# A change to a kernel

A Trainium2 kernel in raw Bass. Each change is traced through the code before it is run; then its result is given, and at the end why.

## The inputs

From the reference program:

~~~python
kernel_name = 'mk_lm_tower_d1_tok_ids4096_r4_4f096e'
~~~

The reference program's inputs, by name, type and shape:

~~~text
x: int32 [8, 512]
L0_tok_probs: float32 [8]
L0_tok_E_in: float32 [8, 50257, 32]
L0_tok_W_out: float32 [8, 1024, 32]
L0_attn_in_proj_w: float32 [1024, 4096]
L0_attn_conv_w: float32 [2048, 4]
L0_attn_conv_b: float32 [2048]
L0_attn_x_proj_w: float32 [96, 2048]
L0_attn_dt_proj_w: float32 [2048, 64]
L0_attn_dt_bias: float32 [2048]
L0_attn_A_log: float32 [2048, 16]
L0_attn_D_param: float32 [2048]
L0_attn_out_proj_w: float32 [1024, 2048]
L0_attn_dt_ln_w: float32 [64]
L0_attn_B_ln_w: float32 [16]
L0_attn_C_ln_w: float32 [16]
L0_ffn_W: float32 [1024, 1024]
L0_ffn_b: float32 [1024]
L0_ffn_A: float32 [64, 1024]
L0_ffn_B: float32 [1024, 64]
L0_ffn_gate_w: float32 [4, 1024]
L0_ffn_gate_b: float32 [4]
~~~

## The kernel

This version passes the check below. Parts that the changes do not touch are left out, as marked.

~~~python
from contextlib import ExitStack
import concourse.bass as bass
from concourse import mybir
ALU = mybir.AluOpType
ACT = mybir.ActivationFunctionType
AX = mybir.AxisListType
F32 = mybir.dt.float32
I32 = mybir.dt.int32
P = 128
TB = 4
GT = 4
EPS_LN = 1e-5
EPS_RMS = 1e-6
NEWTON = 3
ROOT_OPS = 2 + 4 * NEWTON
NORM_OPS = 4 + ROOT_OPS + 1
STEPS = 64
E1_AT = 0
E2_AT = (1, 4, 7, 14)
E3_AT = (3, 6, 9, 16)
L2_AT = 19
F_AT = 24
FL_AT = 24
ROUTE_T_AT = 27
X_AT = 34
XP_LAG = 4
BC_AT = 54
BCT_AT = 55
DT_AT = (10, 9, 9, 9)
DELTA_LAG = (2, 3, 3, 3)
GATHER_AT = 40
IN_TILES = ([(18 + k, 16 + k) for k in range(6)] + [(32, 22), (33, 23)] + [(X_AT + k, k) for k in range(16)]
            + [(50 + k, 24 + k) for k in range(8)])
IN_AT = {step: e for e, (step, tile) in enumerate(IN_TILES)}
EVAC_AT = [24 if step == 23 else step + 2 for step, tile in IN_TILES]
STREAM = sorted([(t, "O", t) for t in range(16)] + [(F_AT + t, "F", t) for t in range(8)]
                + [(step, "I", e) for e, (step, tile) in enumerate(IN_TILES)])
PLACE = {(kind, k): pos for pos, (step, kind, k) in enumerate(STREAM)}
def dt_tiles(s):
    g, i = s // 16, s % 16 - DT_AT[s // 16]
    return [i] if s >= 0 and 0 <= i < GT else []
def ge(eng, sem, value):
    if isinstance(value, int) and value <= 0:
        return
    eng.wait_ge(sem, value)
class It:
    def __init__(self, b, nb):
        known = isinstance(b, int)
        self.b = b
        self.scan = not known or 0 <= b < nb
        self.behind = not known or 1 <= b <= nb
        self.ahead = not known or b + 1 < nb
# ... lines 53 to 59 left out
    def w_slot(self, kind, k):
        return PLACE[kind, k] % 4
    def w_count(self, kind, k):
        pos = PLACE[kind, k]
        return self.w_base + sum(self.ahead if STREAM[p][1] == "I" else self.behind for p in range(pos % 4, pos, 4))
def build(nc, ids, ein, wout, probs_col, w_in, conv_w, conv_b, wx, dtw, dt_bias, a_log, d_par, ln_w,
          w_o, w_f, ag, bt, gate_b, out):
    NB, L, H = out.shape
    DT = conv_w.shape[1]
    KH = H // P
    R = dtw.shape[0]
    N = a_log.shape[2]
    E = wx.shape[2]
    LR = bt.shape[0] - 1
    NR = ag.shape[2] - LR
    GROUPS = DT // GT
    assert GROUPS * N == STEPS and L == TB * P
    h_dram = nc.dram_tensor("h_spill", (NB, L, H), F32, kind="Internal").ap()
    xc_dram = nc.dram_tensor("xc_spill", (NB, DT, P, L), F32, kind="Internal").ap()
    sz_dram = nc.dram_tensor("silu_z_spill", (NB, DT, P, L), F32, kind="Internal").ap()
    y_dram = nc.dram_tensor("y_spill", (NB, DT, P, L), F32, kind="Internal").ap()
    b_dram = nc.dram_tensor("b_rows", (NB, 1, N * L), F32, kind="Internal").ap()
    with ExitStack() as ctx:
        def sb(name, shape, dt=F32):
            return ctx.enter_context(nc.sbuf_tensor(name, shape, dt))
        def psum(name, shape):
            return ctx.enter_context(nc.psum_tensor(name, shape, F32))
        def sem(name):
            return ctx.enter_context(nc.semaphore(name))
# ... lines 89 to 109 left out
        dt_sb = sb("dt_sb", [P, 2, GT, L])
        u_sb = sb("u_sb", [P, 2, GT, L])
        sp_tmp = sb("sp_tmp", [P, 2, L])
# ... lines 113 to 146 left out
        hT_ps = psum("hT_ps", [P, 2, L])
        w_loaded = [sem(f"w_loaded{j}") for j in range(4)]
        w_used = [sem(f"w_used{j}") for j in range(4)]
        y_loaded = [sem(f"y_loaded{j}") for j in range(2)]
        y_stored = [sem(f"y_stored{j}") for j in range(2)]
        b_loaded = [sem(f"b_loaded{j}") for j in range(4)]
        u_loaded = [sem(f"u_loaded{j}") for j in range(2)]
        cz_stored = [sem(f"cz_stored{j}") for j in range(4)]
        z_stored = [sem(f"z_stored{j}") for j in range(4)]
        low_loaded = [sem(f"low_loaded{j}") for j in range(TB)]
        xcg_loaded, szg_loaded, dtw_loaded, idx_loaded, res_loaded = (
            sem(n) for n in ("xcg_loaded", "szg_loaded", "dtw_loaded", "idx_loaded", "res_loaded"))
        h_stored, out_stored, b_stored, consts = (sem(n) for n in ("h_stored", "out_stored", "b_stored", "consts"))
        hT_ready, back_mm, dt_mm, o_step, o_mm, l3_mm, fl_mm, rt_mm, f_mm, e1_mm, e2_mm, e3_mm, i_mm, xp_mm, bct_mm = (
            sem(n) for n in ("hT_ready", "back_mm", "dt_mm", "o_step", "o_mm", "l3_mm", "fl_mm", "rt_mm", "f_mm",
                             "e1_mm", "e2_mm", "e3_mm", "i_mm", "xp_mm", "bct_mm"))
        scan_done, stt_done, gate_done, o_added, f_added, conv_done, e2_norm, h2n_done, shifted, routed, bc_done, c_copied = (
            sem(n) for n in ("scan_done", "stt_done", "gate_done", "o_added", "f_added", "conv_done", "e2_norm",
                             "h2n_done", "shifted", "routed", "bc_done", "c_copied"))
        e_chain, l_chain, conv_chain, sh_chain, rt_chain, bc_chain = (
            sem(n) for n in ("e_chain", "l_chain", "conv_chain", "sh_chain", "rt_chain", "bc_chain"))
        setup_v, setup_a, setup_p = sem("setup_v"), sem("setup_a"), sem("setup_p")
        exp_done, e1_evac, e2_copied, e3_evac, l3_evac, i_evac, silu_done, dt_evac, sp_chain, sp_done, exp_scores, rt_evac, bct_evac = (
            sem(n) for n in ("exp_done", "e1_evac", "e2_copied", "e3_evac", "l3_evac", "i_evac", "silu_done",
                             "dt_evac", "sp_chain", "sp_done", "exp_scores", "rt_evac", "bct_evac"))
        mul_done, dtu_chain, dtu_done, yg_done = (sem(n) for n in ("mul_done", "dtu_chain", "dtu_done", "yg_done"))
        NCONST = 12
        block = ctx.enter_context(nc.Block())
        def run(eng, step, nb=NB):
            for b in (-1, 0):
                for s in range(STEPS):
                    step(It(b, nb), s)
            with eng.Fori(1, nb - 2) as b:
                for s in range(STEPS):
                    step(It(b, nb), s)
            for b in (nb - 2, nb - 1, nb):
                for s in range(STEPS if b < nb else F_AT + 11):
                    step(It(b, nb), s)
        @block.sync
        def _(sp):
            def load_w(it, kind, k, src):
                j = it.w_slot(kind, k)
                ge(sp, w_used[j], it.w_count(kind, k))
                sp.dma_start(w_ring[:, j, :], src).then_inc(w_loaded[j], 16)
            def step(it, s):
# ... lines 192 to 211 left out
                G = GROUPS * it.b + g
# ... lines 213 to 227 left out
                if n == 2 and (it.scan if g < 3 else it.ahead):
# ... lines 229 to 236 left out
                    sp.dma_start(u_sb[:, gi % 2, :, :], xc_dram[bass.ds(bn, 1), 4 * gi:4 * gi + 4, :, :]
                                  .rearrange("o i p t -> p (o i) t")).then_inc(u_loaded[gi % 2], 16)
                def load_szg(b, g, pair):
                    sp.wait_ge(z_stored[2 * pair], 16 * (4 * b + g + 1))
                    sp.wait_ge(z_stored[2 * pair + 1], 16 * (4 * b + g + 1))
                    sp.dma_start(szg[:, :, :], sz_dram[bass.ds(b, 1), 4 * g + 2 * pair:4 * g + 2 * pair + 2, :, :]
                                  .rearrange("o i p t -> p (o i) t")).then_inc(szg_loaded, 16)
# ... lines 244 to 252 left out
                if n == 2 and (it.scan if g else it.scan_before):
                    gp, by = (g - 1) % GROUPS, it.b if g else it.b - 1
                    sp.wait_ge(yg_done, 4 * (G - 1) + 2)
                    sp.nop(nofuse=True)
                    load_szg(by, gp, 1)
# ... lines 258 to 262 left out
            run(sp, step)
        @block.gpsimd
        def _(pool):
            nc.gpsimd.memset(zero_sb, 0.0).then_inc(setup_p, 1)
            pool.wait_ge(setup_p, 1)
            nc.gpsimd.affine_select(out=ident[:, :], in_=zero_sb, compare_op=ALU.not_equal, fill=1.0, base=0,
                                    pattern=[[-1, P]], channel_multiplier=1).then_inc(setup_p, 1)
            nc.gpsimd.memset(xm[:], 1.0).then_inc(setup_p, 1)
            def gather(bb, tb):
                if tb == 0:
                    pool.wait_ge(idx_loaded, 16 * (bb + 1))
                ge(pool, e2_mm, 4 * bb)
                if not isinstance(bb, int) or bb >= 3:
                    pool.wait_ge(f_mm, 2 * (bb - 2))
                pool.nop(nofuse=True)
                nc.gpsimd.indirect_dma_start(
                    out=low[:, tb, :], out_offset=None, in_=ein,
                    in_offset=bass.IndirectOffsetOnAxis(ap=idx[:, tb:tb + 1], axis=0)).then_inc(low_loaded[tb], 16)
            def delta(gn, p, i):
                base = 2 * (4 * gn + i)
                pool.wait_ge(dt_evac, 4 * gn + i + 1)
                pool.wait_ge(sp_done, 4 * gn + i + 1)
                pool.nop(nofuse=True)
                nc.gpsimd.tensor_scalar(dt_sb[:, p, i, :], dt_sb[:, p, i, :], 0.0, None, ALU.max).then_inc(dtu_chain, 1)
                pool.wait_ge(dtu_chain, base + 1)
                nc.gpsimd.tensor_tensor(dt_sb[:, p, i, :], dt_sb[:, p, i, :], sp_tmp[:, i % 2, :], ALU.add) \
                    .then_inc(dtu_chain, 1)
                pool.wait_ge(dtu_chain, base + 2)
                if i == 0:
                    pool.wait_ge(u_loaded[p], 8 * (gn - p) + 16)
                nc.gpsimd.tensor_tensor(u_sb[:, p, i, :], u_sb[:, p, i, :], dt_sb[:, p, i, :], ALU.mult) \
                    .then_inc(dtu_done, 1)
            def step(it, s):
                S, g, n = STEPS * it.b + s, s // 16, s % 16
                G = GROUPS * it.b + g
                if it.scan:
                    pool.wait_ge(b_loaded[s % 4], 16 * (16 * it.b + s // 4 + 1))
                    for i in range(GT):
                        if n == 0:
                            pool.wait_ge(dtu_done, 4 * G + i + 1)
                        ge(pool, scan_done, 4 * (S - 1) + i + 1)
                        nc.gpsimd.tensor_tensor(dBx[:, i, :], u_sb[:, g % 2, i, :], b_row[:, s % 4, :], ALU.mult) \
                            .then_inc(mul_done, 1)
                if n in (1, 3) and (it.scan if g else it.scan_before):
                    for k in range(2):
                        i = n - 1 + k
                        pool.wait_ge(gate_done, 4 * (G - 1) + i + 1)
                        if k == 0:
                            pool.wait_ge(szg_loaded, 16 * (2 * (G - 1) + n // 2 + 1))
                        nc.gpsimd.tensor_tensor(xcg[:, i, :], xcg[:, i, :], szg[:, k, :], ALU.mult).then_inc(yg_done, 1)
                if n >= 2 and (it.scan if g < 3 else it.ahead):
                    for i in dt_tiles(s - DELTA_LAG[g]):
                        delta(G + 1, (g + 1) % 2, i)
                if it.ahead2 and GATHER_AT <= s < GATHER_AT + 2 * TB and (s - GATHER_AT) % 2 == 0:
                    gather(it.b + 2, (s - GATHER_AT) // 2)
            for tb in range(TB):
                gather(0, tb)
            run(pool, step)
        @block.tensor
        def _(pe):
            pe.wait_ge(consts, 16 * NCONST)
            pe.wait_ge(setup_p, 3)
            def states_transposed(it, s, tb):
                S, G = STEPS * it.b + s, GROUPS * it.b + s // 16
                if tb == 0:
                    pe.wait_ge(scan_done, 4 * S + 4)
                if s % 16 == 0 and tb < 2:
                    ge(pe, gate_done, 4 * (G - 1) + tb + 3)
                ge(pe, stt_done, 4 * S + tb - 1)
                for i in range(GT):
                    mm = nc.tensor.transpose(hT_ps[:, tb % 2, i * P:(i + 1) * P],
                                             h_sb[:, s % 2, i, tb * P:(tb + 1) * P], ident[:, :])
                mm.then_inc(hT_ready, 1)
            def y_back(it, s, half):
                G = GROUPS * it.b + s // 16
                for i in (2 * half, 2 * half + 1):
                    if i == 0:
                        pe.wait_ge(stt_done, 4 * (STEPS * it.b + s))
                    elif i >= 2:
                        pe.wait_ge(gate_done, 4 * (G - 1) + i - 1)
                    for tb in range(TB):
                        mm = nc.tensor.transpose(hT_ps[:, i % 2, tb * P:(tb + 1) * P], y_acc[:, tb, i * P:(i + 1) * P],
                                                 ident[:, :])
                    mm.then_inc(back_mm, 1)
            def dt_raw(it, s, i):
                g, bb = s // 16, it.b + 1
                gn = GROUPS * it.b + g + 1
                if i == 0:
                    pe.wait_ge(dtw_loaded, 16 * (gn + 1))
                    if g == 0 and it.ahead:
                        pe.wait_ge(e3_evac, 4 * bb + 3)
# ... lines 354 to 362 left out
            def out_rows(it, s, m):
# ... lines 364 to 369 left out
                if kp == 0 and i == 0:
                    if half == 0 and tb == 0 and it.ahead_before:
                        pe.wait_ge(i_evac, 32 * (it.b + 1))
                    elif half == 1:
                        pe.wait_ge(o_added, 8 * bb + tb + 1)
                mm = nc.tensor.matmul(fill_ps[:, tb, :], y_in[:, p, i, tb * P:(tb + 1) * P],
                                      w_ring[:, j, i * L:(i + 1) * L], start=(kp == 0 and i == 0),
# ... lines 377 to 380 left out
                    pe.sem_inc(o_step, 1)
                    if kp == 7:
                        pe.sem_inc(o_mm, 1)
            def dense_rows(it, s, m):
                bb, t = it.b - 1, s - F_AT
                half, kp, i, tb = t // 4, t % 4, m // 4, m % 4
                j = it.w_slot("F", t)
                if m == 0:
                    pe.wait_ge(w_loaded[j], 16 * (it.w_count("F", t) + 1))
                    if t == 0:
                        pe.wait_ge(l3_evac, 4 * bb + 4)
                        if it.ahead:
                            pe.wait_ge(i_evac, 32 * (it.b + 1) + 6)
                if half == 1 and kp == 0 and i == 0:
                    pe.wait_ge(f_added, 8 * bb + tb + 1)
                mm = nc.tensor.matmul(fill_ps[:, tb, :], h2nT[:, 2 * kp + i, tb * P:(tb + 1) * P],
                                      w_ring[:, j, i * L:(i + 1) * L], start=(kp == 0 and i == 0), stop=False)
                if m == 7:
                    mm.then_inc(w_used[j], 1)
            def low_rank_rows(it, half):
                bb = it.b - 1
                pe.wait_ge(rt_evac, bb + 1)
                for tb in range(TB):
                    mm = nc.tensor.matmul(fill_ps[:, tb, :], xmT[:, tb * P:(tb + 1) * P], bt_sb[:, half * L:(half + 1) * L],
                                          start=False, stop=True)
                mm.then_inc(f_mm, 1)
            def in_rows(it, e, part):
                bb, j, bank = it.b + 1, it.w_slot("I", e), e % 4
                if part == 0:
                    pe.wait_ge(w_loaded[j], 16 * (it.w_count("I", e) + 1))
                    if e == 0:
                        pe.wait_ge(e3_evac, 4 * bb + 4)
                    if e < 4 and it.behind:
                        pe.wait_ge(o_added, 8 * it.b)
                    elif 6 <= e < 10 and it.behind:
                        pe.wait_ge(f_added, 8 * it.b)
                    else:
                        ge(pe, i_evac, 32 * bb + e - 3)
                for k in (2 * part, 2 * part + 1):
                    mm = nc.tensor.matmul(fill_ps[:, bank, :], w_ring[:, j, k * P:(k + 1) * P], hnT[:, k, :],
                                          start=(k == 0), stop=(k == KH - 1))
                if part == 3:
                    mm.then_inc(i_mm, 1)
                    pe.wait_ge(i_mm, 32 * bb + e + 1)
                    pe.sem_inc(w_used[j], 1)
            def fill(it, s, part):
                if it.behind and s < 16:
                    for m in (2 * part, 2 * part + 1):
                        out_rows(it, s, m)
                if it.behind and F_AT <= s < F_AT + 8:
                    for m in (2 * part, 2 * part + 1):
                        dense_rows(it, s, m)
                if it.ahead and s in IN_AT:
                    in_rows(it, IN_AT[s], part)
            def before(it, s):
# ... lines 436 to 444 left out
                if it.behind and s == ROUTE_T_AT:
                    pe.wait_ge(routed, bb + 1)
                    for tb in range(TB):
                        mm = nc.tensor.transpose(x_ps[0:LR + 1, tb * P:(tb + 1) * P], xm[:, tb, :], ident[:, :])
# ... lines 449 to 469 left out
                if it.ahead and s == BCT_AT:
                    pe.wait_ge(bc_done, bb + 1)
                    ge(pe, dt_evac, 16 * it.b + 16)
                    for tb in range(TB):
                        mm = nc.tensor.transpose(m_ps[0:R + N, tb * P:(tb + 1) * P], bcn[:, tb, 0:R + N], ident[:, :])
                    mm.then_inc(bct_mm, 1)
            def after(it, s):
# ... lines 477 to 479 left out
                if it.behind and L2_AT <= s < L2_AT + TB:
                    tb = s - L2_AT
                    pe.wait_ge(h2n_done, 4 * bb + tb + 1)
                    if tb:
                        pe.wait_ge(l3_evac, 4 * bb + tb)
                    elif it.ahead:
                        pe.wait_ge(e3_evac, 4 * (it.b + 1) + 4)
                    else:
                        pe.wait_ge(rt_evac, bb)
                        pe.wait_ge(dt_evac, min(16 * it.b + 8, 16 * NB))
                    for k in range(KH):
                        mm = nc.tensor.transpose((m_ps if k < 4 else x_ps)[:, (k % 4) * P:(k % 4 + 1) * P],
# ... lines 492 to 494 left out
                if it.ahead and s in E2_AT:
# ... lines 496 to 500 left out
                    if tb == 3 and it.scan:
                        pe.wait_ge(dt_evac, 16 * it.b + 8)
                    for half, bank in enumerate((m_ps, x_ps)):
                        for k in range(2):
# ... lines 505 to 507 left out
                if it.ahead and s in E3_AT:
                    tb = E3_AT.index(s)
                    pe.wait_ge(e2_norm, 4 * bb + tb + 1)
                    pe.wait_ge(e2_copied, 4 * bb + tb + 1)
                    for k in range(KH):
                        mm = nc.tensor.transpose((m_ps if k < 4 else x_ps)[:, (k % 4) * P:(k % 4 + 1) * P],
                                                 hn[:, k * P:(k + 1) * P], ident[:, :])
                    mm.then_inc(e3_mm, 1)
            def step(it, s):
                before(it, s)
                back = s % 16 == 0 and (it.scan if s else it.scan_before)
# ... lines 519 to 533 left out
        def _(dve):
            dve.wait_ge(consts, 16 * NCONST)
            dve.wait_ge(setup_a, 1)
            nc.vector.tensor_scalar(a_sb[:], a_sb[:], -1.0, None, ALU.mult).then_inc(setup_v, 1)
            def linked(chain, at, ins):
                ins.then_inc(chain, 1)
                dve.wait_ge(chain, at)
            def accumulate(it, s, tb):
                S, n = STEPS * it.b + s - 1, (s - 1) % 16
                dve.wait_ge(hT_ready, 4 * S + tb + 1)
                if n == 0:
                    nc.vector.tensor_scalar(y_acc[:, tb, :], hT_ps[:, tb % 2, :], c_now[:, tb, n:n + 1], None, ALU.mult) \
                        .then_inc(stt_done, 1)
                else:
                    dve.wait_ge(stt_done, 4 * (S - 1) + tb + 1)
                    nc.vector.scalar_tensor_tensor(out=y_acc[:, tb, :], in0=hT_ps[:, tb % 2, :],
                                                   scalar=c_now[:, tb, n:n + 1], in1=y_acc[:, tb, :],
                                                   op0=ALU.mult, op1=ALU.add).then_inc(stt_done, 1)
            def gate(it, s, i):
                G = GROUPS * it.b + s // 16 - 1
                gp = (s // 16 - 1) % GROUPS
                dve.wait_ge(back_mm, 4 * G + i + 1)
                if i == 0:
                    dve.wait_ge(xcg_loaded, 16 * (G + 1))
                nc.vector.scalar_tensor_tensor(out=xcg[:, i, :], in0=xcg[:, i, :], scalar=d_sb[:, 4 * gp + i:4 * gp + i + 1],
                                               in1=hT_ps[:, i % 2, :], op0=ALU.mult, op1=ALU.add).then_inc(gate_done, 1)
            def inverse_root(v, y, tmp, chain, at):
                linked(chain, at + 1, nc.vector.tensor_scalar(tmp.bitcast(I32), v.bitcast(I32), 1, None,
                                                              ALU.arith_shift_right))
                linked(chain, at + 2, nc.vector.tensor_scalar(y.bitcast(I32), tmp.bitcast(I32), -1.0, float(0x5F3759DF),
                                                              ALU.mult, ALU.add))
                for k in range(NEWTON):
                    linked(chain, at + 4 * k + 3, nc.vector.tensor_tensor(tmp, y, y, ALU.mult))
                    linked(chain, at + 4 * k + 4, nc.vector.tensor_tensor(tmp, tmp, v, ALU.mult))
                    linked(chain, at + 4 * k + 5, nc.vector.tensor_scalar(tmp, tmp, -0.5, 1.5, ALU.mult, ALU.add))
                    linked(chain, at + 4 * k + 6, nc.vector.tensor_tensor(y, y, tmp, ALU.mult))
            def layernorm(src0, src1, dst, chain, base, last):
                linked(chain, base + 1, nc.vector.bn_stats(stats[:, 0, :], src0))
                linked(chain, base + 2, nc.vector.bn_stats(stats[:, 1, :], src1))
                dve.nop(nofuse=True)
                linked(chain, base + 3, nc.vector.bn_aggr(mv[:, :], stats[:, :, :].rearrange("p a b -> p (a b)")))
                linked(chain, base + 4, nc.vector.tensor_scalar(mv[:, 1:2], mv[:, 1:2], EPS_LN, None, ALU.add))
                inverse_root(mv[:, 1:2], rstd[:, :], rtmp[:, 0:1], chain, base + 4)
                nc.vector.tensor_scalar(dst[:, 0:L], src0, mv[:, 0:1], rstd[:, 0:1], ALU.subtract, ALU.mult) \
                    .then_inc(chain, 1)
                nc.vector.tensor_scalar(dst[:, L:2 * L], src1, mv[:, 0:1], rstd[:, 0:1], ALU.subtract, ALU.mult) \
                    .then_inc(last, 1)
                dve.wait_ge(chain, base + NORM_OPS)
            def embed_norm(it, tb):
                bb = it.b + 1
                dve.wait_ge(e2_mm, 4 * bb + tb + 1)
                ge(dve, e3_mm, 4 * bb + tb)
                ge(dve, e2_norm, 4 * bb + tb)
                layernorm(m_ps[:, :], x_ps[:, :], hn, e_chain, NORM_OPS * (4 * bb + tb), e2_norm)
            def second_stats(it, half, blocks):
                bb = it.b - 1
                dve.wait_ge(o_added, 8 * bb + 4 * half + 4)
                for tb in blocks:
                    nc.vector.bn_stats(stats2[:, tb, half, :], res[:, tb, half * L:(half + 1) * L]).then_inc(l_chain, 1)
            def second_moments(it):
                base = (3 * TB + 1 + ROOT_OPS) * (it.b - 1)
                dve.wait_ge(l_chain, base + 2 * TB)
                for tb in range(TB):
                    dve.nop(nofuse=True)
                    nc.vector.bn_aggr(mv2[:, tb, :], stats2[:, tb, :, :].rearrange("p a b -> p (a b)")).then_inc(l_chain, 1)
                dve.wait_ge(l_chain, base + 3 * TB)
                linked(l_chain, base + 3 * TB + 1, nc.vector.tensor_scalar(mv2[:, :, 1], mv2[:, :, 1], EPS_LN, None, ALU.add))
                inverse_root(mv2[:, :, 1], rstd2[:, :], rtmp[:, 0:TB], l_chain, base + 3 * TB + 1)
            def second_norm(it, tb):
                bb = it.b - 1
                if tb:
                    dve.wait_ge(l3_mm, 4 * bb + tb)
                else:
                    dve.wait_ge(h_stored, 16 * 4 * min(it.b + 2, NB) if isinstance(it.b, int) else 64 * (it.b + 2))
                nc.vector.tensor_scalar(h_row[:, :], res[:, tb, :], mv2[:, tb, 0:1], rstd2[:, tb:tb + 1],
                                        ALU.subtract, ALU.mult).then_inc(h2n_done, 1)
            def add_rows(it, half, done, mm):
                bb = it.b - 1
                dve.wait_ge(mm, 2 * bb + half + 1)
                if half == 0:
                    dve.wait_ge(res_loaded, 16 * (bb + 1))
                for tb in range(TB):
                    nc.vector.tensor_tensor(res[:, tb, half * L:(half + 1) * L], res[:, tb, half * L:(half + 1) * L],
                                            fill_ps[:, tb, :], ALU.add).then_inc(done, 1)
            def conv(it, e):
                bb, base = it.b + 1, 4 * (16 * (it.b + 1) + e)
                c = cz[:, e % 4, :]
                x = xin[:, e % 2, :]
                ge(dve, cz_stored[e % 4], 16 * (4 * bb + e // 4))
                ge(dve, xp_mm, 16 * bb + e - 3)
                if e == 0 and it.behind:
                    dve.wait_ge(out_stored, 16 * it.b)
                nc.vector.memset(x[:, 0:3], 0.0).then_inc(conv_chain, 1)
                dve.wait_ge(conv_chain, base + 1)
                dve.wait_ge(i_evac, 32 * bb + IN_AT[X_AT + e] + 1)
                linked(conv_chain, base + 2, nc.vector.tensor_scalar(c, x[:, 0:L], cw_sb[:, e, 0:1], cb_sb[:, e:e + 1],
                                                                     ALU.mult, ALU.add))
                for k in (1, 2):
                    linked(conv_chain, base + 2 + k, nc.vector.scalar_tensor_tensor(
                        out=c, in0=x[:, k:k + L], scalar=cw_sb[:, e, k:k + 1], in1=c, op0=ALU.mult, op1=ALU.add))
                nc.vector.scalar_tensor_tensor(out=c, in0=x[:, 3:3 + L], scalar=cw_sb[:, e, 3:4], in1=c,
                                               op0=ALU.mult, op1=ALU.add).then_inc(conv_done, 1)
            def scores(it):
                bb, base = it.b - 1, 2 * (it.b - 1)
                x = x_ps[:, 0:TB * (LR + NR)].rearrange("p (b c) -> p b c", b=TB)
                dve.wait_ge(fl_mm, bb + 1)
                linked(sh_chain, base + 1, nc.vector.tensor_tensor(route[:, 0, :, :], x[:, :, LR:LR + NR], gb_sb[:, :, :],
                                                                   ALU.add))
                linked(sh_chain, base + 2, nc.vector.tensor_reduce(route1[:, 0, :], route[:, 0, :, :], AX.X, ALU.max))
                nc.vector.tensor_tensor(route[:, 0, :, :], route[:, 0, :, :],
                                        route1[:, 0, :].unsqueeze(2).to_broadcast([P, TB, NR]), ALU.subtract) \
                    .then_inc(shifted, 1)
            def choose(it):
                bb, base = it.b - 1, 10 * (it.b - 1)
                x = x_ps[:, 0:TB * (LR + NR)].rearrange("p (b c) -> p b c", b=TB)
                ex, pr, mk = route[:, 1, :, :], route[:, 0, :, :], route[:, 2, :, :]
                total, top, inv = route1[:, 1, :], route1[:, 2, :], route1[:, 3, :]
                at = [base]
                def then(ins):
                    at[0] += 1
                    linked(rt_chain, at[0], ins)
                dve.wait_ge(exp_scores, bb + 1)
                then(nc.vector.tensor_reduce(total, ex, AX.X, ALU.add))
                then(nc.vector.reciprocal(inv, total))
                then(nc.vector.tensor_tensor(pr, ex, inv.unsqueeze(2).to_broadcast([P, TB, NR]), ALU.mult))
                then(nc.vector.tensor_reduce(top, pr, AX.X, ALU.max))
                then(nc.vector.reciprocal(inv, top))
                then(nc.vector.tensor_tensor(mk[:, :, 0], top, inv, ALU.mult))
                then(nc.vector.tensor_tensor(ex, pr, top.unsqueeze(2).to_broadcast([P, TB, NR]), ALU.is_lt))
                for r in range(1, NR):
                    then(nc.vector.tensor_tensor(mk[:, :, r], mk[:, :, r - 1], ex[:, :, r - 1], ALU.mult))
                if it.ahead_before:
                    dve.wait_ge(i_mm, 32 * (it.b + 1))
                else:
                    dve.wait_ge(rt_mm, bb)
                lo = 0
                for r, hi in enumerate((8, 16, 32, 64)):
                    ins = nc.vector.tensor_tensor(xm[:, :, lo:hi], x[:, :, lo:hi],
                                                  mk[:, :, r:r + 1].to_broadcast([P, TB, hi - lo]), ALU.mult)
                    lo = hi
                ins.then_inc(routed, 1)
            def project_norms(it):
                bb, base = it.b + 1, (5 + ROOT_OPS) * (it.b + 1)
# ... lines 677 to 694 left out
                nc.vector.tensor_tensor(bcn[:, :, :], sq, lnw_sb[:, :].unsqueeze(1).to_broadcast([P, TB, E]), ALU.mult) \
                    .then_inc(bc_done, 1)
            def step(it, s):
                S, n = STEPS * it.b + s, s % 16
                last = it.scan if s else it.scan_before
                for i in range(GT):
                    if it.scan:
                        dve.wait_ge(exp_done, 4 * S + i + 1)
                        dve.wait_ge(mul_done, 4 * S + i + 1)
                        if i == 0:
                            ge(dve, hT_ready, 4 * (S - 1))
                        nc.vector.tensor_tensor_scan(h_sb[:, s % 2, i, :], dA[:, i, :], dBx[:, i, :], 0.0,
                                                     ALU.mult, ALU.add).then_inc(scan_done, 1)
                    if last:
                        accumulate(it, s, i)
# ... lines 710 to 714 left out
                if it.behind and s in (8, 16):
                    add_rows(it, s // 8 - 1, o_added, o_mm)
                if it.behind and 9 <= s < 9 + TB:
                    second_stats(it, 0, (s - 9,))
                if it.behind and s in (17, 18):
                    second_stats(it, 1, (2 * (s - 17), 2 * (s - 17) + 1))
                if it.behind and s == 18:
                    second_moments(it)
                if it.behind and L2_AT <= s < L2_AT + TB:
                    second_norm(it, s - L2_AT)
                if it.behind and s == FL_AT + 1:
                    scores(it)
                if it.behind and s == FL_AT + 2:
                    choose(it)
                if it.behind and s == F_AT + 4:
                    add_rows(it, 0, f_added, f_mm)
                if it.ahead and s - 2 in E2_AT:
                    embed_norm(it, E2_AT.index(s - 2))
                if it.ahead and 0 <= s - 2 - X_AT < 16:
                    conv(it, s - 2 - X_AT)
                if it.ahead and s == BC_AT:
                    project_norms(it)
                if s == 0 and it.scan:
                    if it.scan_before:
                        dve.wait_ge(stt_done, 4 * S)
                    dve.wait_ge(bc_done, it.b + 1)
                    nc.vector.tensor_copy(c_now[:, :, :], bcn[:, :, R + N:E]).then_inc(c_copied, 1)
                    dve.wait_ge(c_copied, it.b + 1)
            run(dve, step)
        @block.scalar
        def _(act):
            act.wait_ge(consts, 16 * NCONST)
            nc.scalar.activation(a_sb[:], a_sb[:], ACT.Exp).then_inc(setup_a, 1)
            act.wait_ge(setup_v, 1)
            def softplus_parts(gn, g, i):
                p, base, tmp = (g + 1) % 2, 2 * (4 * gn + i), sp_tmp[:, i % 2, :]
                ct = 4 * ((g + 1) % GROUPS) + i
                act.wait_ge(dt_mm, 4 * gn + i + 1)
                nc.scalar.activation(dt_sb[:, p, i, :], m_ps[:, :], ACT.Identity, bias=dtb_sb[:, ct:ct + 1]) \
                    .then_inc(dt_evac, 1)
                act.wait_ge(dt_evac, 4 * gn + i + 1)
                ge(act, dtu_done, 4 * gn + i - 1)
                nc.scalar.activation(tmp, dt_sb[:, p, i, :], ACT.Abs).then_inc(sp_chain, 1)
                act.wait_ge(sp_chain, base + 1)
                nc.scalar.activation(tmp, tmp, ACT.Exp, scale=-1.0).then_inc(sp_chain, 1)
                act.wait_ge(sp_chain, base + 2)
                nc.scalar.activation(tmp, tmp, ACT.Ln, bias=1.0).then_inc(sp_done, 1)
            def b_broadcast(b, s):
                S, n, j = STEPS * b + s, s % 16, s % 4
                if s == 0:
                    act.wait_ge(b_stored, 16 * (b + 1))
                ge(act, mul_done, 4 * (S - 3))
                act.dma_start(b_row[:, j, :], b_dram[bass.ds(b, 1), 0, n * L:(n + 1) * L].to_broadcast([P, L])) \
                    .then_inc(b_loaded[j], 16)
            def step(it, s):
                S, g, n = STEPS * it.b + s, s // 16, s % 16
                G = GROUPS * it.b + g
                if it.scan:
                    for i in range(GT):
                        if n == 0:
                            act.wait_ge(dtu_done, 4 * G + i + 1)
                        ge(act, scan_done, 4 * (S - 1) + i + 1)
                        nc.scalar.activation(dA[:, i, :], dt_sb[:, g % 2, i, :], ACT.Exp,
                                             scale=a_sb[:, 4 * g + i, n:n + 1]).then_inc(exp_done, 1)
                if it.behind and L2_AT + 2 <= s < L2_AT + 2 + TB:
                    tb, bb = s - L2_AT - 2, it.b - 1
                    act.wait_ge(l3_mm, 4 * bb + tb + 1)
                    for k, bank in enumerate((m_ps, x_ps)):
                        ins = nc.scalar.activation(h2nT[:, 4 * k:4 * k + 4, tb * P:(tb + 1) * P],
                                                   bank[:, :].rearrange("p (k t) -> p k t", k=4), ACT.Copy)
                    ins.then_inc(l3_evac, 1)
                if it.ahead and s - 2 in E3_AT:
                    tb, bb = E3_AT.index(s - 2), it.b + 1
                    act.wait_ge(e3_mm, 4 * bb + tb + 1)
                    if tb == 0 and it.ahead_before:
                        act.wait_ge(i_mm, 32 * (it.b + 1))
                    for k, bank in enumerate((m_ps, x_ps)):
                        ins = nc.scalar.activation(hnT[:, 4 * k:4 * k + 4, tb * P:(tb + 1) * P],
                                                   bank[:, :].rearrange("p (k t) -> p k t", k=4), ACT.Copy)
# ... lines 794 to 815 left out
                if n in (2, 4) and (it.scan if g else it.scan_before):
                    gp, p = (g - 1) % GROUPS, n // 2 - 1
                    by = it.b if g else it.b - 1
                    act.wait_ge(yg_done, 4 * (G - 1) + 2 * p + 2)
                    act.dma_start(y_dram[bass.ds(by, 1), 4 * gp + 2 * p:4 * gp + 2 * p + 2, :, :]
                                  .rearrange("o i p t -> p (o i) t"), xcg[:, 2 * p:2 * p + 2, :]) \
                        .then_inc(y_stored[p], 16)
                if it.behind and s == FL_AT + 2:
                    act.wait_ge(shifted, bb + 1)
                    nc.scalar.activation(route[:, 1, :, :], route[:, 0, :, :], ACT.Exp).then_inc(exp_scores, 1)
                if it.behind and s == F_AT + 9:
                    act.wait_ge(f_added, 8 * bb + 8)
                    act.dma_start(out[bass.ds(bb, 1), :, :].rearrange("o (b p) h -> p (o b) h", p=P), res[:, :, :]) \
                        .then_inc(out_stored, 16)
                bb = it.b + 1
                if it.ahead and s == E1_AT + 1:
                    act.wait_ge(e1_mm, bb + 1)
                    for k in range(2):
                        for half, bank in enumerate((m_ps, x_ps)):
                            ins = nc.scalar.activation(lowT[:, 2 * half:2 * half + 2, k, :],
                                                       bank[:, :].rearrange("p (b k t) -> p b k t", b=2, k=2)[:, :, k, :],
                                                       ACT.Copy, scale=pc_sb[:, k:k + 1])
                    ins.then_inc(e1_evac, 1)
                if it.ahead and s - 3 in E2_AT:
                    tb = E2_AT.index(s - 3)
                    act.wait_ge(e2_norm, 4 * bb + tb + 1)
                    ge(act, h_stored, 16 * (4 * bb + tb))
                    if tb == 0:
                        ge(act, bc_done, bb)
                    for k, bank in enumerate((m_ps, x_ps)):
                        ins = nc.scalar.activation(h_row[:, k * L:(k + 1) * L], bank[:, :], ACT.Copy)
                    ins.then_inc(e2_copied, 1)
                    act.wait_ge(e2_copied, 4 * bb + tb + 1)
                    act.dma_start(h_dram[bass.ds(bb, 1), tb * P:(tb + 1) * P, :].rearrange("o p h -> (o p) h"), h_row[:, :]) \
                        .then_inc(h_stored, 16)
                for e in (e for e in range(2 * DT) if it.ahead and EVAC_AT[e] == s):
                    c = IN_TILES[e][1]
                    act.wait_ge(i_mm, 32 * bb + e + 1)
                    if c < 16:
                        ge(act, conv_done, 16 * bb + c - 1)
                        if c < 2 and it.behind:
                            act.wait_ge(out_stored, 16 * it.b)
                        nc.scalar.activation(xin[:, c % 2, 3:3 + L], fill_ps[:, e % 4, :], ACT.Copy).then_inc(i_evac, 1)
                    else:
                        z = c - 16
                        ge(act, z_stored[z % 4], 16 * (4 * bb + z // 4))
                        if z < 4 and it.behind:
                            act.wait_ge(o_mm, 2 * it.b)
                        nc.scalar.activation(z_st[:, z % 4, :], fill_ps[:, e % 4, :], ACT.Silu).then_inc(i_evac, 1)
                        act.wait_ge(i_evac, 32 * bb + e + 1)
                        act.dma_start(sz_dram[bass.ds(bb, 1), z, :, :].rearrange("o p t -> (o p) t"), z_st[:, z % 4, :]) \
                            .then_inc(z_stored[z % 4], 16)
                if it.ahead and 0 <= s - 3 - X_AT < 16:
                    c = s - 3 - X_AT
                    act.wait_ge(conv_done, 16 * bb + c + 1)
                    nc.scalar.activation(cz[:, c % 4, :], cz[:, c % 4, :], ACT.Silu).then_inc(silu_done, 1)
                    act.wait_ge(silu_done, 16 * bb + c + 1)
# ... lines 873 to 876 left out
def kernel(**inputs):
# ... lines 878 to 905 left out
    for name, v in laid.items():
        arrays[name] = _np.ascontiguousarray(v)
        args.append(nc.dram_tensor(name, v.shape, _mybir.dt.from_np(v.dtype), kind="ExternalInput").ap())
    out = nc.dram_tensor("out", (8, 512, h), _mybir.dt.from_np(_np.dtype("float32")), kind="ExternalOutput").ap()
# ... lines 910 to 913 left out
~~~

## The check

Each version is built for the chip and then run in the instruction-level simulator with its race detector on. The run must end, and the outputs must be finite and agree with the reference within bounds. A version can fail by a data race, a semaphore race, a deadlock, NaN or inf, wrong values, a read of memory that it has not written, or a refusal by the build. The simulator fills memory that was never written with NaN and refuses most reads of bytes that still belong to an earlier tile. The race detector takes semaphore waits and drains, with what follows from them, as order. Queue order serves between TensorE's matmuls and transposes, except in the row-tile case below; on another engine it does not order a compute instruction's write after an earlier compute instruction's read, whatever the distance. It also counts as data races, when nothing orders them, two engines on one PSUM bank and 32-partition quadrant, reads included; two matmuls from different row tiles of one tiling mode into one bank and quadrant; and two Pool instructions in which different Q7 cores both read or both write the same 16 partitions, the cores being counted from each operand's start partition. A wait on an engine's compute instruction covers its earlier compute instructions. Most reads of SBUF or PSUM bytes last written under another tensor's name are refused, padding included.

## Change 1, to the kernel above

~~~diff
--- before.py
+++ after.py
@@ -17,7 +17,8 @@
 STEPS = 64
 E1_AT = 0
 E2_AT = (1, 4, 7, 14)
-E3_AT = (3, 6, 9, 16)
+E_NORM_AT = (3, 6, 9, 15)
+E3_AT = (3, 6, 9, 15)
 L2_AT = 19
 F_AT = 24
 FL_AT = 24
@@ -27,10 +28,9 @@
 BC_AT = 54
 BCT_AT = 55
 DT_AT = (10, 9, 9, 9)
-DELTA_LAG = (2, 3, 3, 3)
 GATHER_AT = 40
-IN_TILES = ([(18 + k, 16 + k) for k in range(6)] + [(32, 22), (33, 23)] + [(X_AT + k, k) for k in range(16)]
-            + [(50 + k, 24 + k) for k in range(8)])
+IN_TILES = ([(17 + k, 16 + k) for k in range(7)] + [(32, 23), (33, 24)] + [(X_AT + k, k) for k in range(16)]
+            + [(step, 25 + k) for k, step in enumerate((50, 51, 52, 53, 55, 57, 59))])
 IN_AT = {step: e for e, (step, tile) in enumerate(IN_TILES)}
 EVAC_AT = [24 if step == 23 else step + 2 for step, tile in IN_TILES]
 STREAM = sorted([(t, "O", t) for t in range(16)] + [(F_AT + t, "F", t) for t in range(8)]
@@ -160,16 +160,16 @@
         hT_ready, back_mm, dt_mm, o_step, o_mm, l3_mm, fl_mm, rt_mm, f_mm, e1_mm, e2_mm, e3_mm, i_mm, xp_mm, bct_mm = (
             sem(n) for n in ("hT_ready", "back_mm", "dt_mm", "o_step", "o_mm", "l3_mm", "fl_mm", "rt_mm", "f_mm",
                              "e1_mm", "e2_mm", "e3_mm", "i_mm", "xp_mm", "bct_mm"))
-        scan_done, stt_done, gate_done, o_added, f_added, conv_done, e2_norm, h2n_done, shifted, routed, bc_done, c_copied = (
+        scan_done, stt_done, gate_done, o_added, f_added, conv_done, e2_norm, h2n_done, shifted, routed, bc_done, c_copied, dt_done = (
             sem(n) for n in ("scan_done", "stt_done", "gate_done", "o_added", "f_added", "conv_done", "e2_norm",
-                             "h2n_done", "shifted", "routed", "bc_done", "c_copied"))
+                             "h2n_done", "shifted", "routed", "bc_done", "c_copied", "dt_done"))
         e_chain, l_chain, conv_chain, sh_chain, rt_chain, bc_chain = (
             sem(n) for n in ("e_chain", "l_chain", "conv_chain", "sh_chain", "rt_chain", "bc_chain"))
         setup_v, setup_a, setup_p = sem("setup_v"), sem("setup_a"), sem("setup_p")
         exp_done, e1_evac, e2_copied, e3_evac, l3_evac, i_evac, silu_done, dt_evac, sp_chain, sp_done, exp_scores, rt_evac, bct_evac = (
             sem(n) for n in ("exp_done", "e1_evac", "e2_copied", "e3_evac", "l3_evac", "i_evac", "silu_done",
                              "dt_evac", "sp_chain", "sp_done", "exp_scores", "rt_evac", "bct_evac"))
-        mul_done, dtu_chain, dtu_done, yg_done = (sem(n) for n in ("mul_done", "dtu_chain", "dtu_done", "yg_done"))
+        mul_done, dtu_done, yg_done = (sem(n) for n in ("mul_done", "dtu_done", "yg_done"))
         NCONST = 12
         block = ctx.enter_context(nc.Block())
         def run(eng, step, nb=NB):
@@ -279,15 +279,7 @@
                     out=low[:, tb, :], out_offset=None, in_=ein,
                     in_offset=bass.IndirectOffsetOnAxis(ap=idx[:, tb:tb + 1], axis=0)).then_inc(low_loaded[tb], 16)
             def delta(gn, p, i):
-                base = 2 * (4 * gn + i)
-                pool.wait_ge(dt_evac, 4 * gn + i + 1)
-                pool.wait_ge(sp_done, 4 * gn + i + 1)
-                pool.nop(nofuse=True)
-                nc.gpsimd.tensor_scalar(dt_sb[:, p, i, :], dt_sb[:, p, i, :], 0.0, None, ALU.max).then_inc(dtu_chain, 1)
-                pool.wait_ge(dtu_chain, base + 1)
-                nc.gpsimd.tensor_tensor(dt_sb[:, p, i, :], dt_sb[:, p, i, :], sp_tmp[:, i % 2, :], ALU.add) \
-                    .then_inc(dtu_chain, 1)
-                pool.wait_ge(dtu_chain, base + 2)
+                pool.wait_ge(dt_done, 4 * gn + i + 1)
                 if i == 0:
                     pool.wait_ge(u_loaded[p], 8 * (gn - p) + 16)
                 nc.gpsimd.tensor_tensor(u_sb[:, p, i, :], u_sb[:, p, i, :], dt_sb[:, p, i, :], ALU.mult) \
@@ -310,9 +302,8 @@
                         if k == 0:
                             pool.wait_ge(szg_loaded, 16 * (2 * (G - 1) + n // 2 + 1))
                         nc.gpsimd.tensor_tensor(xcg[:, i, :], xcg[:, i, :], szg[:, k, :], ALU.mult).then_inc(yg_done, 1)
-                if n >= 2 and (it.scan if g < 3 else it.ahead):
-                    for i in dt_tiles(s - DELTA_LAG[g]):
-                        delta(G + 1, (g + 1) % 2, i)
+                if n >= 12 and (it.scan if g < 3 else it.ahead):
+                    delta(G + 1, (g + 1) % 2, n - 12)
                 if it.ahead2 and GATHER_AT <= s < GATHER_AT + 2 * TB and (s - GATHER_AT) % 2 == 0:
                     gather(it.b + 2, (s - GATHER_AT) // 2)
             for tb in range(TB):
@@ -390,7 +381,7 @@
                     if t == 0:
                         pe.wait_ge(l3_evac, 4 * bb + 4)
                         if it.ahead:
-                            pe.wait_ge(i_evac, 32 * (it.b + 1) + 6)
+                            pe.wait_ge(i_evac, 32 * (it.b + 1) + 7)
                 if half == 1 and kp == 0 and i == 0:
                     pe.wait_ge(f_added, 8 * bb + tb + 1)
                 mm = nc.tensor.matmul(fill_ps[:, tb, :], h2nT[:, 2 * kp + i, tb * P:(tb + 1) * P],
@@ -412,7 +403,7 @@
                         pe.wait_ge(e3_evac, 4 * bb + 4)
                     if e < 4 and it.behind:
                         pe.wait_ge(o_added, 8 * it.b)
-                    elif 6 <= e < 10 and it.behind:
+                    elif 7 <= e < 11 and it.behind:
                         pe.wait_ge(f_added, 8 * it.b)
                     else:
                         ge(pe, i_evac, 32 * bb + e - 3)
@@ -579,6 +570,13 @@
                 nc.vector.tensor_scalar(dst[:, L:2 * L], src1, mv[:, 0:1], rstd[:, 0:1], ALU.subtract, ALU.mult) \
                     .then_inc(last, 1)
                 dve.wait_ge(chain, base + NORM_OPS)
+            def softplus_sum(gn, p, pair):
+                dve.wait_ge(dt_evac, 4 * gn + 2 * pair + 2)
+                dve.wait_ge(sp_done, 2 * gn + pair + 1)
+                for k in range(2):
+                    raw = dt_sb[:, p, 2 * pair + k, :]
+                    nc.vector.scalar_tensor_tensor(out=raw, in0=raw, scalar=0.0, in1=sp_tmp[:, k, :],
+                                                   op0=ALU.max, op1=ALU.add).then_inc(dt_done, 1)
             def embed_norm(it, tb):
                 bb = it.b + 1
                 dve.wait_ge(e2_mm, 4 * bb + tb + 1)
@@ -728,8 +726,12 @@
                     choose(it)
                 if it.behind and s == F_AT + 4:
                     add_rows(it, 0, f_added, f_mm)
-                if it.ahead and s - 2 in E2_AT:
-                    embed_norm(it, E2_AT.index(s - 2))
+                if it.ahead and s in E_NORM_AT:
+                    embed_norm(it, E_NORM_AT.index(s))
+                if n >= 2 and (it.scan if s // 16 < 3 else it.ahead):
+                    for i in dt_tiles(s - 2):
+                        if i % 2:
+                            softplus_sum(GROUPS * it.b + s // 16 + 1, (s // 16 + 1) % 2, i // 2)
                 if it.ahead and 0 <= s - 2 - X_AT < 16:
                     conv(it, s - 2 - X_AT)
                 if it.ahead and s == BC_AT:
@@ -753,12 +755,13 @@
                 nc.scalar.activation(dt_sb[:, p, i, :], m_ps[:, :], ACT.Identity, bias=dtb_sb[:, ct:ct + 1]) \
                     .then_inc(dt_evac, 1)
                 act.wait_ge(dt_evac, 4 * gn + i + 1)
-                ge(act, dtu_done, 4 * gn + i - 1)
+                ge(act, dt_done, 4 * gn + 2 * (i // 2))
                 nc.scalar.activation(tmp, dt_sb[:, p, i, :], ACT.Abs).then_inc(sp_chain, 1)
                 act.wait_ge(sp_chain, base + 1)
                 nc.scalar.activation(tmp, tmp, ACT.Exp, scale=-1.0).then_inc(sp_chain, 1)
-                act.wait_ge(sp_chain, base + 2)
-                nc.scalar.activation(tmp, tmp, ACT.Ln, bias=1.0).then_inc(sp_done, 1)
+                if i % 2:
+                    act.wait_ge(sp_chain, base + 2)
+                    nc.scalar.activation(sp_tmp[:, :, :], sp_tmp[:, :, :], ACT.Ln, bias=1.0).then_inc(sp_done, 1)
             def b_broadcast(b, s):
                 S, n, j = STEPS * b + s, s % 16, s % 4
                 if s == 0:
@@ -772,7 +775,7 @@
                 if it.scan:
                     for i in range(GT):
                         if n == 0:
-                            act.wait_ge(dtu_done, 4 * G + i + 1)
+                            act.wait_ge(dt_done, 4 * G + i + 1)
                         ge(act, scan_done, 4 * (S - 1) + i + 1)
                         nc.scalar.activation(dA[:, i, :], dt_sb[:, g % 2, i, :], ACT.Exp,
                                              scale=a_sb[:, 4 * g + i, n:n + 1]).then_inc(exp_done, 1)
@@ -836,8 +839,8 @@
                                                        bank[:, :].rearrange("p (b k t) -> p b k t", b=2, k=2)[:, :, k, :],
                                                        ACT.Copy, scale=pc_sb[:, k:k + 1])
                     ins.then_inc(e1_evac, 1)
-                if it.ahead and s - 3 in E2_AT:
-                    tb = E2_AT.index(s - 3)
+                if it.ahead and s - 1 in E_NORM_AT:
+                    tb = E_NORM_AT.index(s - 1)
                     act.wait_ge(e2_norm, 4 * bb + tb + 1)
                     ge(act, h_stored, 16 * (4 * bb + tb))
                     if tb == 0:
~~~

### Trace

1. Hunks in diff order.
- Constants: `E_NORM_AT` is new and `E3_AT[3]` goes 16→15. `DELTA_LAG` goes. `IN_TILES` is reordered, which shifts `IN_AT`, `EVAC_AT`, `STREAM`, the `w_ring` slots and the `fill_ps` banks.
- Semaphores: `dt_done` is added, `dtu_chain` dropped.
- Pool `delta`: the max and the add go; it waits `dt_done`, then multiplies `u_sb` by `dt_sb`.
- Pool `step`: `delta` now runs at n = 12..15 with i = n-12.
- PE `dense_rows`: the `i_evac` count goes 6→7. `in_rows`: the `f_added` window becomes 7..10.
- DVE `softplus_sum`: new, on `dt_sb` and `sp_tmp`, incrementing `dt_done`.
- DVE `step`: `embed_norm` moves to `E_NORM_AT`, and `softplus_sum` is called for odd i of `dt_tiles(s - 2)`.
- ACT `softplus_parts`: Abs waits `dt_done`; one Ln covers both halves of `sp_tmp`, so `sp_done` counts pairs.
- ACT `step`: exps wait `dt_done`; the `h_row` copy moves to `s - 1 in E_NORM_AT`.

2. `IN_TILES`: 7 + 2 + 16 + 7 = 32 entries. Tiles 16..22 run at steps 17..23, tiles 23 and 24 at 32 and 33, tiles 0..15 at 34..49, tiles 25..31 at 50, 51, 52, 53, 55, 57, 59. Every tile occurs once. `conv` looks its index up with `IN_AT[X_AT + e]`, now 9 + e, so it follows the shift. The seven tiles ahead of F are e = 0..6, so `32 * (it.b + 1) + 7` covers them before F writes `fill_ps`. The first four entries after F, e = 7..10, use banks 3, 0, 1, 2 and wait `f_added`. These counts agree.

3. Can the fourth embedding block still advance? PE `after` at 14 issues E2 tb=3. DVE at 15 runs `embed_norm`. ACT at 16 waits `e2_norm` and copies to `h_row`. PE `after` at 15 issues E3, waiting `e2_copied`, an ACT step-16 event. The exps at the head of ACT step 16 need `scan_done` from DVE step 15 and `dt_done`, neither of which needs PE past its step-15 transposes. Blocks 0..2 have the same offsets (E3 at 3, copy at 4). ACT evacuates E3 at 17, and `in_rows` e = 0 at 17 waits `e3_evac, 4 * bb + 4`. Lines 794 to 815 and PE's order inside `step` are partly left out; the printed parts show no cycle here.

4. Is the Ln over both halves ordered? For i = 1, `act.wait_ge(sp_chain, base + 2)` with base = 2*(4gn+1) requires both Exps of the pair. Overwriting the pair waits `dt_done >= 4*gn + 2*(i//2)`, meaning every earlier pair has been summed. `softplus_sum` waits `sp_done >= 2*gn + pair + 1`, one per pair, and `dt_evac` for both tiles. Operands: `scalar_tensor_tensor` on VectorE takes two SBUF tensors starting at partition 0, the same quadrant, so the Trainium skill's page "VectorE: DVE Perf Modes" raises no hang there.

5. Does Pool ask for `dt_done` at a step where DVE can supply it? Take groups 1..3 first, `DT_AT` = 9. `dt_tiles(s - 2)` gives i = 1 at n - 2 = 10, so n = 12, and i = 3 at n = 14. Pool's `delta` i = 0 is at n = 12, i = 1 at 13, i = 2 at 14, i = 3 at 15. Pool step 12 issues its four `mul_done` multiplies before `delta`, so DVE step 12 can scan and then sum pair 0. It just fits, with both engines in the same step.

6. Now group 0, `DT_AT[0]` = 10. `dt_tiles(s - 2)` gives i = 0 at s = 12, which `if i % 2:` skips. Then i = 1 comes at s = 13, where pair 0 is summed, and i = 3 at s = 15. Pool's call is `delta(G + 1, (g + 1) % 2, n - 12)`, i.e. i = 0 at s = 12, one step earlier than the sum. Does a line close that gap?

7. Values at b = 0, s = 12. Pool: G = 0, gn = 1, so `pool.wait_ge(dt_done, 4 * gn + i + 1)` asks for 5. Increments so far: for b = -1, `it.scan` is false and groups 0..2 are skipped; group 3 runs under `it.ahead` with gn = 4*(-1)+3+1 = 0, giving two pairs, `dt_done` = 4. The fifth increment is the first one of pair 0 for gn = 1, in DVE step 13. No other printed line increments `dt_done`, and the name is new in this diff, so an unaltered left-out line cannot hold it.

8. DVE step 13, b = 0, has `dve.wait_ge(mul_done, 4 * S + i + 1)` ahead of its first scan, S = 13, so 53 for i = 0. `mul_done` is incremented only by Pool's dBx multiplies. Pool has issued steps 0..12, 13*4 = 52, and its next multiply is at the head of step 13, behind the blocked `delta`. The scan sits before `softplus_sum` in the DVE program, and the queue is in order.
   - Pool step 12 waits `dt_done` 5 from DVE step 13.
   - DVE step 13 waits `mul_done` 53 from Pool step 13.
   The cycle is closed, independent of timing.

9. Might the former kernel's `delta` at 12 explain this away? It used lag 2 with per-tile `sp_done` from ACT, whose step-11 to step-13 work did not require the DVE scan of step 13 to have begun for tile 0. The pairing moves the supply for tile 0 to DVE step 13, so the former schedule gives no cover.

10. Remaining places. `u_sb` and `dt_sb` reuse two groups later: ACT's overwrite follows `scan_done`, which follows `mul_done`, which follows Pool's earlier `delta`. For b = -1 there are no scans, so group 3 (pairs at s = 60 and 62, `delta` at 60..63) runs freely and the prologue completes. No race shows in the printed lines up to b = 0, s = 12.

11. Weighing: the moved E3/E2 schedule, the input reorder and the paired Ln are consistent in the printed lines. The Pool/DVE cycle at b = 0, s = 12/13 is certain on every schedule and is met in the first scanned batch. The forecast is a hang, with Pool on `dt_done >= 5` and DVE on `mul_done >= 53`.

Verdict before the run: it deadlocks (chance of passing: 3 in 100).

### Result

The version deadlocked.

~~~text
DeadlockException: Deadlock detected!
simulate(): machine quiescent with 26 timeline(s) still parked — deadlock:
  core 0 I-1504: parked on SemWait { wait: SyncWait { sync_type: semaphore, id: 166, ant_name: Some("dt_done"), wait_mode: sem_ge_imm, wait_value: Some(5), wait_reg: None }, receive_overhead_ns: 8 }
  core 0 I-156: parked on SemWait { wait: SyncWait { sync_type: semaphore, id: 141, ant_name: Some("dt_mm"), wait_mode: sem_ge_imm, wait_value: Some(8), wait_reg: None }, receive_overhead_ns: 0 }
  core 0 I-16504: parked on SemWait { wait: SyncWait { sync_type: semaphore, id: 189, ant_name: Some("mul_done"), wait_mode: sem_ge_imm, wait_value: Some(53), wait_reg: None }, receive_overhead_ns: 11 }
  core 0 I-26267: parked on SemWait { wait: SyncWait { sync_type: semaphore, id: 154, ant_name: Some("scan_done"), wait_mode: sem_ge_imm, wait_value: Some(53), wait_reg: None }, receive_overhead_ns: 8 }
  core 0 I-5945: parked on SemWait { wait: SyncWait { sync_type: semaphore, id: 155, ant_name: Some("stt_done"), wait_mode: sem_ge_imm, wait_value: Some(49), wait_reg: None }, receive_overhead_ns: 29 }
[cut]
~~~

## Trying a fix

Steps 6 to 8 found it: `dt_done` 5 is Pool's wait in step 12 and `mul_done` 53 is DVE's in step 13. Group 0's products must start at 13; the sums cannot move earlier, as group 0's `DT_AT` is 10. The other groups already fit.

~~~diff
--- before.py
+++ after.py
@@ -304,5 +304,6 @@
                         nc.gpsimd.tensor_tensor(xcg[:, i, :], xcg[:, i, :], szg[:, k, :], ALU.mult).then_inc(yg_done, 1)
                 if n >= 12 and (it.scan if g < 3 else it.ahead):
-                    delta(G + 1, (g + 1) % 2, n - 12)
+                    for i in (((), (0,), (1,), (2, 3))[n - 12] if g == 0 else (n - 12,)):
+                        delta(G + 1, (g + 1) % 2, i)
                 if it.ahead2 and GATHER_AT <= s < GATHER_AT + 2 * TB and (s - GATHER_AT) % 2 == 0:
                     gather(it.b + 2, (s - GATHER_AT) // 2)
~~~

In group 0 Pool now asks for pair 0 at steps 13 and 14 and for pair 1 at 15, each after that step's multiplies, so DVE can reach its sums at 13 and 15. The products keep their order, and all four precede step 16, so no count changes. What remains is a fault hidden behind the first batch: the earlier embedding block, the reordered input tiles, or a left-out line on `z_stored` or the shared banks. Chance of passing: 77 in 100.

The patched version passed the check.

The run confirms that moving group 0's products cures the deadlock; the patched version was not run on a chip. Compared with change 1, products 0, 1 and 2 of group 0 each come a step later, and products 2 and 3 share step 15. "the sums cannot move earlier" is not shown: `DT_AT` puts tile 1 at step 11, and the call of `softplus_parts` is left out. No other printed place needs mending.

## Why change 1 failed

The rule comes from the code: each engine's program is in order, and a wait is met only by an increment that can be reached without passing that wait. Before the change Pool did the max and the add itself, on ACT's `dt_evac` and `sp_done` for a single tile, so its step-12 call needed no DVE sum. A chip would hang too (not run); the Trainium skill's page "Debugging Trainium Hangs" lists an unsatisfiable set of semaphore waits as a cause.

The trace in hindsight. The forecast was right, by the true cause. Steps 6 to 8 decided it, and their counts hold. Step 9 leans on the call of `softplus_parts`, which is not printed, so the printed lines do not place its "step-11 to step-13 work"; that the former kernel passes bears out its conclusion, and the finding does not need it. Step 10 names `u_sb` and `dt_sb` but argues from ACT's overwrite, which is of `dt_sb` alone: `u_sb` is refilled by SP's load, and the lines just before that load are left out. Step 3 names its left-out lines. Step 5's same-step fit for groups 1 to 3 was not tried with scans in the failing run, which stopped in group 0 of b = 0. The patched version keeps their calls at n = 12 to 15 and passed, which bears the step out. The trace named no second fault, and the patched version is consistent with the input reorder and the paired Ln being sound for this check.

To carry over. When a result is produced in pairs and its consumer keeps a fixed step, compare producer and consumer steps for every group's entry in the schedule table (`DT_AT`), and check whether the producer's step needs work queued behind the consumer's wait.
